# A change to a kernel

A Trainium2 kernel in raw Bass. Each change is traced through the code before it is run; then its result is given, and at the end why.

## The inputs

The reference program's inputs, by name, type and shape:

~~~text
L0_attn_x: float32 [8, 512, 128]
L0_attn_P_q: float32 [16, 128, 64]
L0_attn_P_k: float32 [16, 128, 64]
L0_attn_P_v: float32 [16, 128, 64]
L0_attn_P_o: float32 [16, 128, 64]
L0_ffn_Wqkv: float32 [6, 128, 3072]
L0_ffn_q_scale: float32 [6, 64]
L0_ffn_k_scale: float32 [6, 64]
L0_ffn_Wo: float32 [6, 1024, 128]
L0_ffn_ln_g: float32 [6, 128]
L0_ffn_ln_b: float32 [6, 128]
L0_ffn_W1: float32 [6, 128, 682]
L0_ffn_b1: float32 [6, 682]
L0_ffn_W2: float32 [6, 341, 128]
L0_ffn_b2: float32 [6, 128]
~~~

## The kernel

This version passes the check below. Parts that the changes do not touch are left out, as marked.

~~~python
from contextlib import ExitStack
import numpy as np
import concourse.bass as bass
from concourse import mybir
F32 = mybir.dt.float32
F32R = mybir.dt.float32r
BF16 = mybir.dt.bfloat16
ALU = mybir.AluOpType
ACT = mybir.ActivationFunctionType
AX = mybir.AxisListType
NB = 8
T = 512
D = 128
P = 128
MT = T // P
H = 16
DH = 64
DEPTH = 6
NI = DEPTH * NB
WIN = 32
G = 4
HG = H // G
CQ = HG * DH
# ... lines 24 to 27 left out
FCH = [(o, min(P, DI - o)) for o in range(0, DI, P)]
NF = len(FCH)
STEPS = H
NEG = -1e30
LN_EPS = 1e-5
def ge(engine, sem, count):
    if isinstance(count, int) and count <= 0:
        return
    engine.wait_ge(sem, count)
# ... lines 37 to 56 left out
def shifted_loads(sp, x_sh, X, batch, done):
    src, dst = tokens(X, batch).rearrange("p (m d) -> p m d", d=D), x_sh.rearrange("p (m d) -> p m d", d=D)
    half = D // 2
    sp.dma_start(dst[:, :, 0:half], src[:, :, 0:half]).then_inc(done, 16)
    sp.dma_start(dst[1:P, :, half:D], src[0:P - 1, :, half:D]).then_inc(done, 16)
    sp.dma_start(dst[0:1, 1:MT, half:D], src[P - 1:P, 0:MT - 1, half:D]).then_inc(done, 16)
def tokens(X, batch):
    return X[:, batch * T:(batch + 1) * T]
# ... lines 65 to 68 left out
def first_attention(nc, dram, X, ident, banks, w, A, S, X0, kept):
    with ExitStack() as ctx:
        sb = lambda name, shape, dt=F32: ctx.enter_context(nc.sbuf_tensor("f_" + name, shape, dt))
        sem = lambda name: ctx.enter_context(nc.semaphore("f_" + name))
# ... lines 73 to 91 left out
        raw = sb("raw", [P, G, 3 * CQ])
        st, ag = sb("st", [P, MT, 6]), sb("ag", [P, MT, 2])
        ve, rstd, mhalf = sb("ve", [P, MT]), sb("rstd", [P, MT]), sb("mhalf", [P, MT])
# ... lines 95 to 98 left out
        w_hi, w_lo, masks_made = (sem(n) for n in ("w_hi", "w_lo", "masks_made"))
        xh_ready, xl_ready = sem("xh_ready"), sem("xl_ready")
        y_ready, y_out = (sem(n) for n in ("y_ready", "y_out"))
# ... lines 102 to 104 left out
        sum_ready, stats_ready, aggr_ready, var_ready, rstd_ready, x_out = (sem(n) for n in ("sum_ready", "stats_ready", "aggr_ready", "var_ready", "rstd_ready", "x_out"))
        half_set, pad_made = sem("half_set"), sem("pad_made")
# ... lines 107 to 119 left out
        with nc.Block() as block:
            @block.sync
            def _(sp):
                sp.dma_start(xt_sb[:, 0, :], dram["xt"][:, 0:T]).then_inc(xt_loaded[0], 16)
                for dst, src, loaded in ((pw[0][:, :], "pq", wq_loaded), (pw[1][:, :], "pk", wk_loaded), (mask_f[:, :, :], "causal", mask_loaded),
                                         (pick_f[:, :, :], "pick", mask_loaded), (pw[2][:, :], "pv", wv_loaded)):
                    sp.dma_start(dst, dram[src]).then_inc(loaded, 16)
                sp.dma_start(xt_sb[:, 1, :], dram["xt"][:, T:2 * T]).then_inc(xt_loaded[1], 16)
                sp.dma_start(po_sb[:, :, :], dram["po"]).then_inc(wo_loaded, 16)
                sp.dma_start(X[:, :].rearrange("p (n d) -> p n d", d=D), dram["x"]).then_inc(x_loaded, 16)
                for dst, src in w.up_loads(dram, 0) + (w.down_load(dram, 0),) + (
                        (raw[:, :, :], dram["qkv"][0]), (w.scales[:, :, :], dram["scales"][0].partition_broadcast(P)),
                        (w.out[:, :, :], dram["wo"][0]), (A["tabs_c"][:, :, :, :], dram["rot_cos"]),
                        (A["tabs_s"][:, :, :, :], dram["rot_sin"]), (masks_f[:, :, :], dram["windows"])):
                    sp.dma_start(dst, src).then_inc(S["weights"], 16)
                for b in range(2, NB):
                    sp.wait_ge(xl_ready, b - 1)
                    sp.dma_start(xt_sb[:, b % 2, :], dram["xt"][:, b * T:(b + 1) * T]).then_inc(xt_loaded[b % 2], 16)
                for b in range(NB):
                    sp.wait_ge(x_out, b + 1)
                    sp.dma_start(tokens(X0, b), tokens(X, b)).then_inc(kept, 16)
                    if b == 0:
                        sp.wait_ge(pad_made, 1)
                        shifted_loads(sp, A["x_sh"], X, 0, S["x_loaded"])
                for done, count in ((x_loaded, 16), (wo_loaded, 16), (xt_loaded[0], 64), (xt_loaded[1], 64)):
                    sp.wait_ge(done, count)
            @block.tensor
            def _(pe):
                def step(b, j, odd):
# ... lines 149 to 171 left out
                    def projected():
                        if a:
# ... lines 174 to 178 left out
                            part, c = a.pos % 2, slice(a.pos // 2 * P, (a.pos // 2 + 1) * P)
# ... lines 180 to 223 left out
            def _(act):
                def high_w(n):
                    part, c = halves[n]
# ... lines 227 to 236 left out
                def step(b, j, odd):
# ... lines 238 to 241 left out
                    def projected():
                        if a:
                            pair, part = (a.k // 2) % 3, a.pos % 2
# ... lines 245 to 287 left out
            def _(pool):
                pool.memset(mhalf[:, :], -0.5).then_inc(half_set, 1)
                pool.memset(A["x_sh"][0:1, D // 2:D], 0.0).then_inc(pad_made, 1)
                pool.wait_ge(half_set, 1)
                def step(b, j, odd):
# ... lines 293 to 303 left out
                    def power(batch):
                        pool.wait_ge(var_ready, batch + 1)
                        pool.tensor_tensor(rstd[:, :], ve[:, :], mhalf[:, :], ALU.pow).then_inc(rstd_ready, 1)
# ... lines 307 to 312 left out
            def _(dve):
                def low_w(n):
                    part, c = halves[n]
                    dve.wait_ge(w_hi, (0, 2, 1, 3, 4, 5).index(n) + 1)
                    dve.tensor_tensor(wl[part][:, c], pw[part][:, c], wh[part][:, c].bitcast(F32), ALU.subtract).then_inc(w_lo, 1)
# ... lines 318 to 326 left out
                def step(b, j, odd):
# ... lines 328 to 331 left out
                    def maxima(turn):
                        if s:
                            for n, i, tile in tiles(s):
                                if n // 2 == turn:
                                    if n % 2 == 0:
                                        dve.wait_ge(logits_ready, 2 * s.k + turn + 1)
                                    ge(dve, exp_ready, 4 * (s.k - 2) + n + 1)
                                    dve.tensor_reduce(negmax[:, s.par, n:n + 1], p_s[tile % F_BANKS][:, 0:(i + 1) * P],
                                                      AX.X, ALU.max, negate=True).then_inc(max_ready, 1)
# ... lines 341 to 366 left out
                    def add(batch):
# ... lines 368 to 371 left out
                        dve.tensor_tensor(xn[:, :], tokens(X, batch), p_z[:, :], ALU.add).then_inc(sum_ready, 1)
                    def stats(batch):
                        dve.wait_ge(sum_ready, batch + 1)
                        statistics(dve, xn, st, ag, ve, stats_ready, aggr_ready, var_ready, batch)
# ... lines 376 to 396 left out
                    if 3 <= b < 7 and j == 1:
                        dve.wait_ge(S["w_hi"], b - 2)
                        low_weights(dve, A, raw[:, b - 3, :], b - 3).then_inc(S["w_lo"], 1)
# ... lines 400 to 405 left out
def statistics(dve, x, st, ag, ve, stats_ready, aggr_ready, var_ready, n):
    for i in range(MT):
        ins = dve.bn_stats(st[:, i, :], x[:, i * D:(i + 1) * D])
    ins.then_inc(stats_ready, 1)
    dve.wait_ge(stats_ready, n + 1)
    dve.memset(ve[:, :], 0.0)
    for i in range(MT):
        ins = dve.bn_aggr(ag[:, i, :], st[:, i, :])
    ins.then_inc(aggr_ready, 1)
    dve.wait_ge(aggr_ready, n + 1)
    dve.tensor_scalar(ve[:, :], ag[:, :, 1], LN_EPS, None, ALU.add).then_inc(var_ready, 1)
def normalise(dve, x, ag, rstd, rstd_ready, out, done, n):
    dve.wait_ge(rstd_ready, n + 1)
    for i in range(MT):
        ins = dve.tensor_scalar(out[:, i * D:(i + 1) * D], x[:, i * D:(i + 1) * D], ag[:, i, 0:1], rstd[:, i:i + 1],
                                ALU.subtract, ALU.mult)
    ins.then_inc(done, 1)
class Weights:
    def __init__(self, nc, ctx):
        sb = lambda name, shape: ctx.enter_context(nc.sbuf_tensor(name, shape, F32))
        self.scales = sb("w_scales", [P, 2, DH])
        self.out = sb("w_out", [P, 8, D])
        self.w1 = sb("w_w1", [P, 2 * DI])
        self.w2 = sb("w_w2", [P, 2, NF, D])
# ... lines 430 to 434 left out
NP = STEPS // 2
LAG_T, LAG_S, LAG_PT, LAG_O, LAG_Y = 2, 4, 6, 7, 7
P_BIAS, P_NORM, P_TURN, P_GATE, P_GATES, P_GELU, P_VALUES, P_X = 1, 1, 2, 3, 4, 5, 6, 7
# ... lines 438 to 447 left out
def prepared(n):
    if n == 0:
        return 0
    return n // NB + 1 if n % NB == 4 and n // NB + 1 < DEPTH else None
def layer_constants(nc, ctx):
    made = {}
    def sb(name, shape, dt=F32):
        made[name] = ctx.enter_context(nc.sbuf_tensor("a_" + name, shape, dt))
# ... lines 456 to 463 left out
def layer_buffers(nc, ctx, made):
    def sb(name, shape, dt=F32):
        made[name] = ctx.enter_context(nc.sbuf_tensor("a_" + name, shape, dt))
    sb("raw", [P, 2, 3 * CQ])
    sb("minus_half", [P, 4 * HG])
# ... lines 469 to 478 left out
    for n in ("V_even", "V_odd"):
        sb(n, [P, G, MT, CQ])
# ... lines 481 to 484 left out
    sb("PT", [P, 2, 8, P])
    sb("OT", [P, 2, 2, CQ])
    for n in ("w1h", "w1l"):
        sb(n, [P, 2, 2 * DI], F32R)
# ... lines 489 to 497 stand in the diff
    for n in ("gate", "h"):
        sb(n, [P, NF, T])
def layer_pads(nc, ctx, A):
    sem = lambda name: ctx.enter_context(nc.semaphore("c_" + name))
    zeroed, made = sem("zeroed"), sem("made")
    with nc.Block() as block:
        @block.gpsimd
        def _(pool):
            pool.memset(A["minus_half"][:, :], -0.5).then_inc(zeroed, 1)
            pool.memset(A["QK"][:, :, :, 0:WIN], 0.0).then_inc(zeroed, 1)
            pool.memset(A["PN"][:, :, :, :], 0.0).then_inc(zeroed, 1)
            pool.memset(A["h"][:, NF - 1, :], 1.0).then_inc(zeroed, 1)
            pool.wait_ge(zeroed, 4)
        @block.vector
        def _(dve):
            dve.memset(A["V_even"][0:WIN, :, 0, :], 0.0).then_inc(made, 1)
            dve.memset(A["f_sh"][0:1, D // 2:D], 0.0).then_inc(made, 1)
            dve.memset(A["gate"][:, NF - 1, :], 0.0).then_inc(made, 1)
            dve.wait_ge(made, 3)
def high_weights(act, A, raw, g):
    return act.activation(A["wh"][:, g, :], raw, ACT.Copy)
def low_weights(dve, A, raw, g):
    return dve.tensor_tensor(A["wl"][:, g, :], raw, A["wh"][:, g, :].bitcast(F32), ALU.subtract)
def rotation(dve, A, w, m):
    swap = lambda x: x.rearrange("p s (h f) -> p s h f", h=2)
# ... lines 523 to 529 stand in the diff
        A[n] for n in ("x_sh", "xh", "xl", "sq", "ssq", "ssqc", "rn", "u", "v", "r"))
    QK, V_even, V_odd, E, PN, negmax, esum, erec, PT, OT = (
        A[n] for n in ("QK", "V_even", "V_odd", "E", "PN", "negmax", "esum", "erec", "PT", "OT"))
# ... lines 533 to 544 stand in the diff
    def split_at(n, p):
        g = p // 2 - 1 if n % NB == NB - 1 and p in (2, 4, 6) else G - 1 if n % NB == 0 and n and p == 0 else None
        if g is None:
            return None
        last = n if g < G - 1 else n - 1
        layer = last // NB + 1
        return (layer, g, last * NP + 2 * g + 2) if layer < DEPTH else None
    up_column = lambda c, part: slice(DI * (1 - part) + FCH[c][0], DI * (1 - part) + FCH[c][0] + FCH[c][1])
    with nc.Block() as block:
        @block.sync
        def _(sp):
            moved = {}
            def move_values(a):
                name = f"v_moved{a.half}_{a.layer}"
                m = 2 * a.half
                sp.wait_ge(S["v_out"], a.k + 1)
                ge(sp, S[name], moved.get(name, 0))
                sp.dma_start(V_even[WIN:KW, a.g, m:m + 2, :], V_odd[0:64, a.g, m:m + 2, :]).then_inc(S[name], 16)
# ... lines 563 to 585 stand in the diff
                        load_raw(l, 0)
                        load_raw(l, 1)
                        ge(sp, S["rot"], MT * (l - 1))
                        sp.dma_start(w.scales[:, :, :], dram["scales"][l].partition_broadcast(P)).then_inc(S["scales"], 16)
                    if (i, p) in ((NB - 1, 3), (NB - 1, 5)):
                        load_raw(l, (p + 1) // 2)
                    if (i, p) == (2, 3):
                        sp.wait_ge(S["biased"], 2 * l)
                        sp.wait_ge(S["w1_lo"], l)
                        for dst, src in w.up_loads(dram, l):
                            sp.dma_start(dst, src).then_inc(S["w1"], 16)
                    if (i, p) == (3, 3):
                        ge(sp, S["down"], (l - 1) * NB)
                        dst, src = w.down_load(dram, l)
                        sp.dma_start(dst, src).then_inc(S["w2"], 16)
                for g in range(G):
                    back = n * NP + p - (2 * g + 2 + LAG_Y)
                    layer = back // (NB * NP) + 1
                    if back >= 0 and back % (NB * NP) == (NB - 1) * NP and layer < DEPTH:
                        sp.wait_ge(S["y"], back + 2 * g + 2)
                        ge(sp, S["wo"], 16 * (G * (layer - 1) + g))
                        sp.dma_start(w.out[:, 2 * g:2 * g + 2, :], dram["wo"][layer][:, 2 * g:2 * g + 2, :]).then_inc(S["wo"], 16)
# ... lines 608 to 613 stand in the diff
            sp.wait_ge(S["f_loaded"], 48 * NI)
            sp.wait_ge(S["wo"], 16 * G * (DEPTH - 1))
            for name in ("raw0", "raw1", "w1"):
                sp.wait_ge(S[name], 32 * (DEPTH - 1))
            for name in ("scales", "w2"):
                sp.wait_ge(S[name], 16 * (DEPTH - 1))
        @block.tensor
        def _(pe):
            def transpose_x(n):
# ... lines 623 to 626 left out
                for i in range(MT):
                    ins = pe.transpose(p_tb[:, i * P:(i + 1) * P], x_sh[:, i * P:(i + 1) * P], ident[:, :])
                ins.then_inc(S["xt"], 1)
            def turn(n):
                f = n - 2
                if 0 <= f < NI:
                    pe.wait_ge(S["normed"], f + 1)
                    ge(pe, S["h"], NF * f)
                    pe.wait_ge(S["qk_out0"], done(n, P_TURN, LAG_T))
# ... lines 636 to 642 stand in the diff
                    if bank is p_ta:
                        pe.wait_ge(S["qk_out0"], done(n, p, LAG_T))
                    else:
                        pe.wait_ge(S["pt_out1"], done(n, p, LAG_PT))
                    if part == 0:
                        if f % NB == 0 and c == 0:
# ... lines 649 to 659 stand in the diff
                    pe.matmul(bank[0:rows, :], w1h[:, l % 2, col], f_xl[:, :], start=False, stop=True).then_inc(S["up"], 1)
            def down(n):
                f = n - 3
                if 0 <= f < NI:
                    l = f // NB
                    if f % NB == 0:
# ... lines 666 to 672 stand in the diff
                            ins = pe.matmul(p_tb[:, i * P:(i + 1) * P], h[0:rows, c, i * P:(i + 1) * P], w.w2[0:rows, l % 2, c, :],
                                            start=(c + i == 0), stop=(c == NF - 1), skip_group_check=True)
                    ins.then_inc(S["down"], 1)
            def shifts(n):
                l = prepared(n)
                if l is not None:
                    ge(pe, S["w1"], 32 * l)
                    ge(pe, S["pt_out1"], done(n, P_BIAS, LAG_PT))
# ... lines 681 to 685 left out
                    ins.then_inc(S["shift"], 1)
            def project(n, p, mm):
                a = pair_at(n, p, 0)
                if a:
                    if p == 0 and mm == 0:
                        pe.wait_ge(S["xl"], n + 1)
                    if a.first and a.half == 0 and mm == 0:
                        pe.wait_ge(S["w_lo"], G * a.layer + a.g + 1)
# ... lines 694 to 711 left out
            def transpose_qk(n, p, mm):
                t = pair_at(n, p, LAG_T)
                if t:
                    f = n - 2
                    pe.wait_ge(S[f"r{mm}"], t.k + 1)
                    ge(pe, S[f"pt_out{mm}"], done(n, p - (mm == 0), LAG_PT))
                    if n == 0:
                        ge(pe, S[f"qk_out{mm}"], t.k)
                    if mm == 1:
                        if p in (P_GATE, P_GATES):
                            ge(pe, S["gate"], NF * f + 1 + (p == P_GATES) if f >= 0 else 0)
                        if p == P_VALUES:
# ... lines 724 to 730 stand in the diff
                    ins.then_inc(S[f"qkt{mm}"], 1)
            def transpose_probs(n, p, hp):
                t = pair_at(n, p, LAG_PT)
                if t:
                    f = n - 2
                    pe.wait_ge(S[f"pn{hp}"], t.k + 1)
# ... lines 737 to 745 stand in the diff
                            ge(pe, S["gate"], NF * (f + 1))
                        if p == P_VALUES:
# ... lines 748 to 754 stand in the diff
                        ins = pe.transpose(p_t[hp][:, i * P:(i + 1) * P], PN[:, t.par, 2 * hp + i // 2, first:first + P], ident[:, :])
                    ins.then_inc(S[f"pt{hp}"], 1)
            def outputs(n, p):
                a, o = pair_at(n, p, 0), pair_at(n, p, LAG_O)
                if o:
                    group = o.group - o.layer * NB * G
                    pe.wait_ge(S["pt_out0"], o.k + 1)
                    pe.wait_ge(S["pt_out1"], o.k + 1)
                    pe.wait_ge(S[f"v_moved{o.half}_{o.layer}"], (group + 1) * 32)
                    if o.half:
                        pe.wait_ge(S[f"v_moved0_{o.layer}"], (group + 1) * 32)
                    pe.wait_ge(S["v_out"], a.k if a else NI * NP)
# ... lines 767 to 776 left out
            def logits(n, p):
                s = pair_at(n, p, LAG_S)
                if s:
                    pe.wait_ge(S["qk_out0"], s.k + 1)
                    pe.wait_ge(S["qk_out1"], s.k + 1)
# ... lines 782 to 799 left out
            def output_projection(n, p):
                y = pair_at(n, p, LAG_Y)
                if y:
# ... lines 803 to 807 left out
                    for mm in range(2):
                        i = 2 * y.half + mm
                        for hp in range(2):
                            ins = pe.matmul(p_y[:, i * P:(i + 1) * P], OT[:, y.par, hp, mm * P:(mm + 1) * P],
                                            w.out[:, 2 * y.g + hp, :], start=(y.pos + hp == 0 and i == 0),
                                            stop=(y.g == G - 1 and hp == 1), skip_group_check=True)
                    ins.then_inc(S["y"], 1)
            def cycle(n, p):
                project(n, p, 0)
                transpose_probs(n, p, 1)
                outputs(n, p)
                logits(n, p)
# ... lines 820 to 850 stand in the diff
                act.wait_ge(S["xt"], n + 1)
                ge(act, S["v"], (n - 1) * NP)
                act.activation(xh[:, n % 2, :], p_tb[:, :], ACT.Copy).then_inc(S["xh"], 1)
            def turned(n):
                f = n - 2
                if 0 <= f < NI:
                    act.wait_ge(S["turned"], f + 1)
                    ge(act, S["up"], 2 * NF * f)
                    act.activation(f_xh[:, :], p_ta[:, :], ACT.Copy).then_inc(S["f_xh"], 1)
            def gate_out(n, c, bank):
                f = n - 2
                if 0 <= f < NI:
                    rows = FCH[c][1]
                    act.wait_ge(S["up"], 2 * NF * f + c + 1)
                    ge(act, S["h"], NF * (f - 1) + c + 1)
                    if c == 0 and f % NB == 0:
                        act.wait_ge(S["biased"], 2 * (f // NB + 1))
                    act.activation(gate[0:rows, c, :], bank[0:rows, :], ACT.Identity,
                                   bias=bias[0:rows, f // NB % 2, 2 * c:2 * c + 1]).then_inc(S["gate"], 1)
            def gelu(n):
                f = n - 2
                if 0 <= f < NI:
                    act.wait_ge(S["gate"], NF * (f + 1))
                    act.activation(gate[:, :, :], gate[:, :, :], ACT.Gelu).then_inc(S["gelu"], 1)
            def split_up(n):
                l = prepared(n)
                if l is not None:
                    ge(act, S["w1"], 32 * l)
                    ge(act, S["up"], 2 * NF * NB * (l - 1))
                    act.activation(w1h[:, l % 2, :], w.w1[:, :], ACT.Copy, scale=w.cols[:, 0:1]).then_inc(S["w1_hi"], 1)
            def split_qkv(n, p):
                split = split_at(n, p)
                if split:
                    layer, g, count = split
                    act.wait_ge(S["v"], count)
                    act.wait_ge(S[f"raw{g % 2}"], 16 * (2 * (layer - 1) + g // 2 + 1))
                    high_weights(act, A, raw[:, g % 2, :], g).then_inc(S["w_hi"], 1)
# ... lines 888 to 922 left out
            def exps(n, p, hp, turn):
                s = pair_at(n, p, LAG_S)
                if s:
                    act.wait_ge(S["max"], s.k + 1)
                    ge(act, S[f"pn{hp}"], s.k - 1)
                    for i in (2 * turn, 2 * turn + 1):
# ... lines 929 to 931 left out
                    if turn:
                        ins.then_inc(S[f"exp{hp}"], 1)
            def cycle(n, p):
                probs(n, p, 1)
# ... lines 936 to 967 stand in the diff
                a = pair_at(n, p, 0)
                if a:
                    pool.wait_ge(S["red"], a.k + 1)
                    ge(pool, S["r0"], a.k - 1)
                    pool.tensor_tensor(rn[:, a.par, :], ssqc[:, a.par, :], minus_half[:, :], ALU.pow).then_inc(S["rn"], 1)
# ... lines 973 to 993 left out
                                       ALU.mult).then_inc(S[f"r{mm}"], 1)
            def cycle(n, p):
                power(n, p)
                probs(n, p, 0)
# ... lines 998 to 1008 stand in the diff
                dve.wait_ge(S["xh"], n + 1)
                dve.tensor_tensor(xl[:, n % 2, :], p_tb[:, :], xh[:, n % 2, :].bitcast(F32), ALU.subtract).then_inc(S["xl"], 1)
            def turned(n):
                f = n - 2
                if 0 <= f < NI:
                    dve.wait_ge(S["f_xh"], f + 1)
                    ge(dve, S["up"], 2 * NF * f)
                    dve.tensor_tensor(f_xl[:, :], p_ta[:, :], f_xh[:, :].bitcast(F32), ALU.subtract).then_inc(S["f_xl"], 1)
            def product(n, c, bank):
                f = n - 2
                if 0 <= f < NI:
                    rows = FCH[c][1]
                    dve.wait_ge(S["up"], 2 * NF * f + NF + c + 1)
                    dve.wait_ge(S["gelu"], f + 1)
                    ge(dve, S["down"], f)
                    dve.scalar_tensor_tensor(h[0:rows, c, :], bank[0:rows, :], bias[0:rows, f // NB % 2, 2 * c + 1:2 * c + 2],
                                             gate[0:rows, c, :], ALU.add, ALU.mult).then_inc(S["h"], 1)
            def feed_forward_out(n):
                f = n - 3
                if 0 <= f < NI:
                    dve.wait_ge(S["down"], f + 1)
                    out = tokens(X, f % NB)
                    dve.tensor_tensor(out, out, p_tb[:, :], ALU.add).then_inc(S["f_out"], 1)
            def stats(n):
                f = n - 2
                if 0 <= f < NI:
                    dve.wait_ge(S["f_loaded"], 48 * (f + 1))
                    statistics(dve, f_sh, st, ag, ve, S["stats"], S["aggr"], S["var"], f)
            def norm(n):
                f = n - 2
                if 0 <= f < NI:
                    ge(dve, S["turned"], f)
                    normalise(dve, f_sh, ag, rstd, S["rstd"], f_xn[:, :], S["normed"], f)
            def split_up(n):
                l = prepared(n)
                if l is not None:
                    dve.wait_ge(S["w1_hi"], l + 1)
                    dve.scalar_tensor_tensor(w1l[:, l % 2, :], w.w1[:, :], w.cols[:, 0:1], w1h[:, l % 2, :].bitcast(F32), ALU.mult,
                                             ALU.subtract).then_inc(S["w1_lo"], 1)
            def biases(n):
                l = prepared(n)
                if l is not None:
                    dve.wait_ge(S["shift"], l + 1)
                    for rows, cols in ((P, slice(0, 2 * NF - 2)), (FCH[-1][1], slice(2 * NF - 2, 2 * NF))):
                        dve.tensor_tensor(bias[0:rows, l % 2, cols], w.cols[0:rows, 2 + cols.start:2 + cols.stop], p_tb[0:rows, cols],
                                          ALU.add).then_inc(S["biased"], 1)
            def split_qkv(n, p):
                split = split_at(n, p)
                if split:
                    layer, g, count = split
                    dve.wait_ge(S["w_hi"], G * layer + g + 1)
                    low_weights(dve, A, raw[:, g % 2, :], g).then_inc(S["w_lo"], 1)
# ... lines 1061 to 1088 left out
            def add(n, p):
                a = pair_at(n, p, 0)
                if a:
                    dve.wait_ge(S["u_rot"], 2 * a.k + 2)
                    dve.wait_ge(S["v_rot1"], a.k + 1)
                    dve.tensor_tensor(u[:, a.par, :], u[:, a.par, :], v[:, :], ALU.add).then_inc(S["u"], 1)
                    if n % NB == NB - 1 and a.layer + 1 < DEPTH and a.g == G - 1:
                        dve.wait_ge(S["scales"], 16 * (a.layer + 1))
                        for mm in range(2):
                            rotation(dve, A, w, 2 * a.half + mm).then_inc(S["rot"], 1)
            def norms(n, p):
                a = pair_at(n, p, 0)
                if a:
# ... lines 1102 to 1104 left out
                    dve.tensor_reduce(ssq[:, a.par, :], sq[:, :].rearrange("p (h f) -> p h f", f=DH), AX.X,
                                      ALU.add).then_inc(S["summed"], 1)
# ... lines 1107 to 1119 left out
            def residual(n):
                b = n - 1
                if 0 <= b < NI:
                    dve.wait_ge(S["y"], (b + 1) * NP)
                    if b == 0:
# ... lines 1125 to 1148 stand in the diff
                clamp(n, p)
                sines(n, p, 1)
                if p == P_NORM:
                    norm(n)
# ... lines 1153 to 1207 stand in the diff
        ident = ctx.enter_context(nc.sbuf_tensor("ident", [P, P], F32))
        psum = ctx.enter_context(nc.psum_tensor("bank", [P, 8, 512], F32))
        banks = [psum[:, i, :] for i in range(8)]
        X0 = nc.dram_tensor("x0_kept", (P, NB * T), F32).ap()
        ident_loaded = ctx.enter_context(nc.semaphore("ident_loaded"))
        with nc.Block() as block:
            @block.sync
            def _(sp):
                sp.dma_start(ident[:, :], dram["ident"]).then_inc(ident_loaded, 16)
                sp.wait_ge(ident_loaded, 16)
        with ExitStack() as inner:
            w = Weights(nc, inner)
            A = layer_constants(nc, inner)
            S = semaphores(nc, inner, "a_", LAYER_SEMS)
            kept = inner.enter_context(nc.semaphore("kept"))
# ... lines 1223 to 1230 stand in the diff
    seen = (q <= k) & (k <= q + WIN)
    windows = np.stack([np.concatenate([seen & (k >= WIN)] + [seen] * 3, 1), np.concatenate([seen] * 4, 1)], 1)
    half = np.arange(0, DH, 2, dtype=f)
    inv = f(1) / f(10000.0) ** (half / f(DH))
    t = np.arange(T, dtype=f)
    freqs = np.concatenate([t[:, None] * inv[None]] * 2, 1)
    base = (half + f(0.4 * DH)) / f(1.4 * DH)
    scale = base[None] ** ((t - f(T // 2)) / f(WIN // 2))[:, None]
# ... lines 1239 to 1251 left out
def kernel(**inputs):
# ... lines 1253 to 1257 left out
    wo = x[f + "Wo"].reshape(DEPTH, 8, P, D).transpose(0, 2, 1, 3)
    scales = np.stack([x[f + "q_scale"], x[f + "k_scale"]], 1)
    w2 = np.zeros((DEPTH, NF * P, D), np.float32)
# ... lines 1261 to 1279 left out
    dram = {n[3:]: nc.dram_tensor(n, a.shape, F32, kind="ExternalInput").ap() for n, a in arrays.items()}
# ... lines 1281 to 1285 left out
~~~

## The check

Each version is built for the chip and then run in the instruction-level simulator with its race detector on. The run must end, and the outputs must be finite and agree with the reference within bounds. A version can fail by a data race, a semaphore race, a deadlock, NaN or inf, wrong values, a read of memory that it has not written, or a refusal by the build. The simulator fills memory that was never written with NaN and refuses most reads of bytes that still belong to an earlier tile.

## Change 1, to the kernel above

~~~diff
--- before.py
+++ after.py
@@ -489,9 +489,11 @@
     sb("bias", [P, 2, 2 * NF])
     for n in ("f_sh", "f_xn"):
         sb(n, [P, T])
-    sb("st", [P, MT, 6])
-    sb("ag", [P, MT, 2])
-    for n in ("ve", "rstd"):
+    for n in ("st", "z_st"):
+        sb(n, [P, MT, 6])
+    for n in ("ag", "z_ag"):
+        sb(n, [P, MT, 2])
+    for n in ("ve", "rstd", "z_ve", "z_rstd"):
         sb(n, [P, MT])
     for n in ("f_xh", "f_xl"):
         sb(n, [P, T], F32R)
@@ -523,7 +525,7 @@
     dve.tensor_tensor(A["rot_c"][:, m, :, :], A["tabs_c"][:, m, :, :], w.scales[:, :, :], ALU.mult)
     return dve.tensor_tensor(swap(A["rot_s"][:, m, :, :]), swap(A["tabs_s"][:, m, :, :]), swap(w.scales[:, :, :])[:, :, ::-1, :],
                              ALU.mult)
-def all_layers(nc, X, ident, psum, banks, A, w, dram, S, kept):
+def all_layers(nc, X, X0, out, ident, psum, banks, A, w, dram, S, kept):
     raw, wh, wl, rot_c, rot_s, masks, ident_b, minus_half = (
         A[n] for n in ("raw", "wh", "wl", "rot_c", "rot_s", "masks", "ident_b", "minus_half"))
     x_sh, xh, xl, sq, ssq, ssqc, rn, u, v, r = (
@@ -533,12 +535,13 @@
     w1h, w1l, bias, f_sh, f_xn, f_xh, f_xl, gate, h = (
         A[n] for n in ("w1h", "w1l", "bias", "f_sh", "f_xn", "f_xh", "f_xl", "gate", "h"))
     st, ag, ve, rstd = (A[n] for n in ("st", "ag", "ve", "rstd"))
+    z_st, z_ag, z_ve, z_rstd = (A[n] for n in ("z_st", "z_ag", "z_ve", "z_rstd"))
     p_qk, p_vo, p_ta, p_tb, p_y = banks[0:2], banks[2], banks[5], banks[6], banks[7]
     p_t = (p_ta, p_tb)
     p_s = psum[:, 3:5, 0:4 * KW]
     def every_iteration(engine, cycle):
-        for n in range(NI + 3):
-            for p in range(NP):
+        for n in range(NI + 1):
+            for p in range(NP if n < NI else LAG_Y):
                 cycle(n, p)
     def done(n, p, lag):
         return max(0, min(n * NP + p - lag + 1, NI * NP))
@@ -563,23 +566,39 @@
                 later = slice(m + 1, min(m + 3, MT))
                 sp.dma_start(V_even[0:WIN, a.g, later, :], V_odd[KW:P, a.g, later.start - 1:later.stop - 1, :]).then_inc(S[name], 16)
                 moved[name] = moved.get(name, 0) + 32
+            def shift(b):
+                sp.wait_ge(S["x_out"], b + 1)
+                ge(sp, S["normed"], b)
+                shifted_loads(sp, f_sh, X, b % NB, S["f_loaded"])
+            def load_x0(b):
+                sp.wait_ge(S["w_lo"], G * DEPTH)
+                sp.wait_ge(kept, 16 * NB)
+                ge(sp, S[f"stored{b % 2}"], 16 * (b // 2))
+                sp.dma_start(raw[:, b % 2, 0:T], tokens(X0, b)).then_inc(S[f"x0_loaded{b % 2}"], 16)
+            def store(b):
+                sp.wait_ge(S["z_out"], b + 1)
+                ge(sp, S[f"stored{b % 2}"], 16 * (b // 2))
+                sp.dma_start(out[:, b * MT:(b + 1) * MT, :],
+                             raw[:, b % 2, 0:T].rearrange("p (n d) -> p n d", d=D)).then_inc(S[f"stored{b % 2}"], 16)
             def load_raw(layer, g):
                 sp.wait_ge(S["w_lo"], G * layer + max(0, g - 1))
                 ge(sp, S[f"raw{g % 2}"], 16 * (2 * (layer - 1) + g // 2))
                 sp.dma_start(raw[:, g % 2, :], dram["qkv"][layer][:, g, :]).then_inc(S[f"raw{g % 2}"], 16)
             def cycle(n, p):
+                if p == P_X and n:
+                    shift(n - 1)
                 a = pair_at(n, p, 0)
                 if a:
                     move_values(a)
-                f = n - 2
-                if p == 0 and 0 <= f < NI:
-                    sp.wait_ge(S["x_out"], f + 1)
-                    ge(sp, S["normed"], f)
-                    shifted_loads(sp, f_sh, X, f % NB, S["f_loaded"])
                 if p == 1 and 1 <= n < NI - 1:
                     sp.wait_ge(S["xt"], n + 1)
                     ge(sp, S["f_out"], n + 2 - NB)
                     shifted_loads(sp, x_sh, X, (n + 1) % NB, S["x_loaded"])
+                if n >= NI - 4:
+                    if p == 1:
+                        load_x0(n - NI + 4)
+                    if p == 4:
+                        store(n - NI + 4)
                 l, i = n // NB + 1, n % NB
                 if l < DEPTH:
                     if (i, p) == (1, 2):
@@ -608,6 +627,15 @@
             sp.wait_ge(S["xt"], 1)
             shifted_loads(sp, x_sh, X, 1, S["x_loaded"])
             every_iteration(sp, cycle)
+            shift(NI - 1)
+            load_x0(5)
+            store(5)
+            load_x0(6)
+            load_x0(7)
+            store(6)
+            store(7)
+            for name in ("stored0", "stored1", "x0_loaded0", "x0_loaded1"):
+                sp.wait_ge(S[name], 16 * NB // 2)
             for name, count in moved.items():
                 sp.wait_ge(S[name], count)
             sp.wait_ge(S["x_loaded"], 48 * NI)
@@ -636,7 +664,7 @@
                     for i in range(MT):
                         ins = pe.transpose(p_ta[:, i * P:(i + 1) * P], f_xn[:, i * P:(i + 1) * P], ident[:, :])
                     ins.then_inc(S["turned"], 1)
-            def up(n, p, c, part, bank):
+            def up(n, p, c, part, bank, tail=False):
                 f = n - 2
                 if 0 <= f < NI:
                     l = f // NB
@@ -649,11 +677,13 @@
                             pe.wait_ge(S["w1_lo"], l + 1)
                         pe.wait_ge(S["f_xl"], f + 1)
                         ge(pe, S["xl"], min(n, NI))
-                        ge(pe, S["gate"], NF * f + c)
+                        ge(pe, S["gate"], NF * f + (c // 2 if tail else c))
+                        if tail:
+                            pe.wait_ge(S["f_out"], f)
                     else:
                         pe.wait_ge(S["gate"], NF * (f + 1))
                         ge(pe, S["f_out"], f)
-                        ge(pe, S["h"], NF * f + c)
+                        ge(pe, S["h"], NF * f + (c // 2 if tail else c))
                     col, rows = up_column(c, part), FCH[c][1]
                     pe.matmul(bank[0:rows, :], w1h[:, l % 2, col], f_xh[:, :], start=True, stop=False)
                     pe.matmul(bank[0:rows, :], w1l[:, l % 2, col], f_xh[:, :], start=False, stop=False)
@@ -666,7 +696,7 @@
                         ge(pe, S["w2"], 16 * l)
                     pe.wait_ge(S["h"], NF * (f + 1))
                     pe.wait_ge(S["qk_out1"], done(n, P_GELU, LAG_T))
-                    ge(pe, S["gate"], NF * min(f + 2, NI))
+                    ge(pe, S["gate"], NF * (f + 2 if n < NI else f + 1))
                     for c in range(NF):
                         rows = FCH[c][1] + (c == NF - 1)
                         for i in range(MT):
@@ -724,7 +754,7 @@
                             ge(pe, S["h"], NF * f + 1 if f >= 0 else 0)
                         if p == P_X and n + 1 < NI:
                             pe.wait_ge(S["xl"], n + 2)
-                        if p == P_BIAS and prepared(n) is not None:
+                        if p == P_BIAS and n < NI and prepared(n) is not None:
                             pe.wait_ge(S["biased"], 2 * prepared(n) + 2)
                     for c in range(4):
                         ins = pe.transpose(p_t[mm][:, c * P:(c + 1) * P], r[:, t.par, mm * 512 + c * P:mm * 512 + (c + 1) * P], ident[:, :])
@@ -737,9 +767,9 @@
                     pe.wait_ge(S[f"qk_out{hp}"], done(n, p - hp, LAG_T))
                     if n == NI:
                         pe.wait_ge(S[f"pt_out{hp}"], t.k)
-                        if hp == 1 and p > P_GATE:
-                            pe.wait_ge(S["gate"], NF * f + p - P_GATE)
-                    if hp == 0:
+                        if hp == 1 and p == 1:
+                            pe.wait_ge(S["f_out"], f)
+                    if hp == 0 and n < NI:
                         if p == P_TURN:
                             ge(pe, S["f_xl"], f + 1)
                         if p == P_GATES:
@@ -748,7 +778,7 @@
                             ge(pe, S["h"], NF * f + 2 if f >= 0 else 0)
                         if p == P_X:
                             ge(pe, S["h"], NF * (f + 1))
-                    if hp == 1 and p == P_GELU + 1:
+                    if hp == 1 and p == P_GELU + 1 and n < NI:
                         ge(pe, S["f_out"], f)
                     for i in range(4):
                         first = KW if i % 2 else 0
@@ -820,31 +850,40 @@
                 transpose_qk(n, p, 0)
                 if p == P_BIAS:
                     shifts(n)
-                if p == P_GATE:
+                if p == P_GATE and n < NI:
                     up(n, p, 0, 0, p_tb)
                 if p == P_X and n + 1 < NI:
                     transpose_x(n + 1)
                 project(n, p, 1)
-                if p == P_TURN:
+                if p == P_TURN and n < NI:
                     turn(n)
-                if p == P_GATES:
+                if p == P_GATES and n < NI:
                     up(n, p, 1, 0, p_tb)
-                if p == P_VALUES:
+                if p == P_VALUES and n < NI:
                     up(n, p, 0, 1, p_tb)
                 if p == P_X:
                     up(n, p, 2, 1, p_ta)
                 values(n, p)
-                if p == P_GATES:
+                if p == P_GATES and n < NI:
                     up(n, p, 2, 0, p_ta)
-                if p == P_VALUES:
+                if p == P_VALUES and n < NI:
                     up(n, p, 1, 1, p_ta)
                 transpose_qk(n, p, 1)
                 output_projection(n, p)
                 transpose_probs(n, p, 0)
-                if p == P_GELU:
+                if p == (P_GELU if n < NI else 0):
                     down(n)
+            def last_feed_forward(f):
+                n = f + 2
+                turn(n)
+                for part in range(2):
+                    for c in range(NF):
+                        up(n, P_X, c, part, p_t[1 - c % 2], tail=True)
+                down(n + 1)
             transpose_x(0)
             every_iteration(pe, cycle)
+            last_feed_forward(NI - 2)
+            last_feed_forward(NI - 1)
         @block.scalar
         def _(act):
             def high_x(n):
@@ -936,32 +975,40 @@
                 outputs(n, p)
                 squares(n, p, 0)
                 queries_and_keys(n, p, 0)
-                if p == P_GATE:
+                if p == P_GATE and n < NI:
                     gate_out(n, 0, p_tb)
                 if p == P_X and n + 1 < NI:
                     high_x(n + 1)
                 squares(n, p, 1)
-                if p == P_TURN:
+                if p == P_TURN and n < NI:
                     turned(n)
-                if p == P_GATES:
+                if p == P_GATES and n < NI:
                     gate_out(n, 1, p_tb)
                 exps(n, p, 0, 0)
                 exps(n, p, 0, 1)
-                if p == P_GATES:
+                if p == P_GATES and n < NI:
                     gate_out(n, 2, p_ta)
                 queries_and_keys(n, p, 1)
                 values(n, p)
                 probs(n, p, 0)
                 exps(n, p, 1, 0)
                 exps(n, p, 1, 1)
-                if p == P_GELU:
+                if p == P_GELU and n < NI:
                     gelu(n)
-                if p == 0:
+                if p == 0 and n < NI:
                     split_up(n)
                 split_qkv(n, p)
+            def last_feed_forward(f):
+                n = f + 2
+                turned(n)
+                for c in range(NF):
+                    gate_out(n, c, p_t[1 - c % 2])
+                gelu(n)
             act.activation(A["first_exp"][:, :], minus_half[:, 0:1], ACT.Exp)
             high_x(0)
             every_iteration(act, cycle)
+            last_feed_forward(NI - 2)
+            last_feed_forward(NI - 1)
         @block.gpsimd
         def _(pool):
             def power(n, p):
@@ -998,11 +1045,21 @@
                 probs(n, p, 1)
                 units(n, p, 1)
                 units(n, p, 0)
-                f = n - 2
-                if p == 0 and 0 <= f < NI:
-                    pool.wait_ge(S["var"], f + 1)
-                    pool.tensor_tensor(rstd[:, :], ve[:, :], minus_half[:, 0:MT], ALU.pow).then_inc(S["rstd"], 1)
+                if p == 0 and n >= 2:
+                    deviation(n - 2)
+                if p == 2 and n >= NI - 4:
+                    last_deviation(n - NI + 4)
+            def deviation(f):
+                pool.wait_ge(S["var"], f + 1)
+                pool.tensor_tensor(rstd[:, :], ve[:, :], minus_half[:, 0:MT], ALU.pow).then_inc(S["rstd"], 1)
+            def last_deviation(b):
+                pool.wait_ge(S["z_var"], b + 1)
+                pool.tensor_tensor(z_rstd[:, :], z_ve[:, :], minus_half[:, 0:MT], ALU.pow).then_inc(S["z_rstd"], 1)
             every_iteration(pool, cycle)
+            last_deviation(5)
+            deviation(NI - 1)
+            last_deviation(6)
+            last_deviation(7)
         @block.vector
         def _(dve):
             def low_x(n):
@@ -1125,24 +1182,32 @@
                         dve.wait_ge(kept, 16 * NB)
                     out = tokens(X, b % NB)
                     dve.tensor_tensor(out, out, p_y[:, :], ALU.add).then_inc(S["x_out"], 1)
+            def last_stats(b):
+                dve.wait_ge(S[f"x0_loaded{b % 2}"], 16 * (b // 2 + 1))
+                dve.wait_ge(S["f_out"], NI - NB + b + 1)
+                dve.tensor_tensor(tokens(X, b), tokens(X, b), raw[:, b % 2, 0:T], ALU.add).then_inc(S["z_sum"], 1)
+                dve.wait_ge(S["z_sum"], b + 1)
+                statistics(dve, tokens(X, b), z_st, z_ag, z_ve, S["z_stats"], S["z_aggr"], S["z_var"], b)
+            def last_norm(b):
+                normalise(dve, tokens(X, b), z_ag, z_rstd, S["z_rstd"], raw[:, b % 2, 0:T], S["z_out"], b)
             def cycle(n, p):
                 if p == P_X:
                     residual(n)
                 maxima(n, p)
-                if p == P_VALUES:
+                if p == P_VALUES and n < NI:
                     product(n, 0, p_tb)
                 if p == P_X and n + 1 < NI:
                     low_x(n + 1)
                 cosines(n, p, 0)
-                if p == P_TURN:
+                if p == P_TURN and n < NI:
                     turned(n)
-                if p == P_VALUES:
+                if p == P_VALUES and n < NI:
                     product(n, 1, p_ta)
                 if p == P_X:
                     product(n, 2, p_ta)
                 sines(n, p, 0)
                 norms(n, p)
-                if p == P_BIAS:
+                if p == P_BIAS and n < NI:
                     split_up(n)
                     biases(n)
                 cosines(n, p, 1)
@@ -1153,55 +1218,40 @@
                 reciprocals(n, p, 0)
                 if p == 0:
                     stats(n)
-                if p == P_GELU:
+                if p == (P_GELU if n < NI else 0):
                     feed_forward_out(n)
+                if p == 3 and n >= NI - 4:
+                    last_norm(n - NI + 4)
                 reciprocals(n, p, 1)
                 add(n, p)
+                if p == 2 and n >= NI - 4:
+                    last_stats(n - NI + 4)
                 split_qkv(n, p)
             low_x(0)
             every_iteration(dve, cycle)
+            residual(NI)
+            turned(NI)
+            last_stats(5)
+            last_norm(5)
+            for c in range(NF):
+                product(NI, c, p_t[1 - c % 2])
+            stats(NI + 1)
+            norm(NI + 1)
+            feed_forward_out(NI + 1)
+            last_stats(6)
+            turned(NI + 1)
+            last_norm(6)
+            for c in range(NF):
+                product(NI + 1, c, p_t[1 - c % 2])
+            feed_forward_out(NI + 2)
+            last_stats(7)
+            last_norm(7)
 LAYER_SEMS = ("xt xh xl x_loaded f_loaded qk_out0 qk_out1 pt0 pt1 pt_out0 pt_out1 v_out o_out o y pn0 pn1 exp0 exp1 logits r0 r1 "
               "qkt0 qkt1 sq0 sq1 qk v max red u u_rot rec0 rec1 rn v_rot0 v_rot1 summed x_out weights w_hi w_lo raw0 raw1 scales "
-              "wo w1 w2 w1_hi w1_lo shift biased rot normed turned f_xh f_xl up gate gelu h down f_out var rstd stats "
+              "x0_loaded0 x0_loaded1 stored0 stored1 z_sum z_stats z_aggr z_var z_rstd z_out wo w1 w2 w1_hi w1_lo shift biased rot normed turned f_xh f_xl up gate gelu h down f_out var rstd stats "
               "aggr").split() + [f"v_moved{i}_{layer}" for i in range(2) for layer in range(DEPTH)]
 def semaphores(nc, ctx, prefix, names):
     return {n: ctx.enter_context(nc.semaphore(prefix + n)) for n in names}
-def last_norm(nc, X, X0, out):
-    with ExitStack() as ctx:
-        sb = lambda name, shape: ctx.enter_context(nc.sbuf_tensor("n_" + name, shape, F32))
-        sem = lambda name: ctx.enter_context(nc.semaphore("n_" + name))
-        y, x0 = sb("y", [P, NB, T]), sb("x0", [P, NB, T])
-        x0_loaded, sum_ready = sem("x0_loaded"), sem("sum_ready")
-        st, ag = sb("st", [P, NB, MT, 6]), sb("ag", [P, NB, MT, 2])
-        ve, rstd, minus_half = sb("ve", [P, NB, MT]), sb("rstd", [P, NB, MT]), sb("minus_half", [P, MT])
-        stats_ready, aggr_ready, var_ready, rstd_ready, y_ready, half_set, stored = (
-            sem(n) for n in ("stats_ready", "aggr_ready", "var_ready", "rstd_ready", "y_ready", "half_set", "stored"))
-        with nc.Block() as block:
-            @block.vector
-            def _(dve):
-                for b in range(NB + 1):
-                    if b < NB:
-                        dve.wait_ge(x0_loaded, 16)
-                        dve.tensor_tensor(X[:, b * T:(b + 1) * T], X[:, b * T:(b + 1) * T], x0[:, b, :],
-                                          ALU.add).then_inc(sum_ready, 1)
-                        dve.wait_ge(sum_ready, b + 1)
-                        statistics(dve, X[:, b * T:(b + 1) * T], st[:, b], ag[:, b], ve[:, b], stats_ready, aggr_ready, var_ready, b)
-                    if b:
-                        normalise(dve, X[:, (b - 1) * T:b * T], ag[:, b - 1], rstd[:, b - 1], rstd_ready, y[:, b - 1, :], y_ready, b - 1)
-            @block.gpsimd
-            def _(pool):
-                pool.memset(minus_half[:, :], -0.5).then_inc(half_set, 1)
-                pool.wait_ge(half_set, 1)
-                for b in range(NB):
-                    pool.wait_ge(var_ready, b + 1)
-                    pool.tensor_tensor(rstd[:, b, :], ve[:, b, :], minus_half[:, :], ALU.pow).then_inc(rstd_ready, 1)
-            @block.sync
-            def _(sp):
-                sp.dma_start(x0[:, :, :], X0.rearrange("p (b t) -> p b t", b=NB)).then_inc(x0_loaded, 16)
-                for b in range(NB):
-                    sp.wait_ge(y_ready, b + 1)
-                    sp.dma_start(out[:, b * MT:(b + 1) * MT, :], y[:, b, :].rearrange("p (n d) -> p n d", d=D)).then_inc(stored, 16)
-                sp.wait_ge(stored, 16 * NB)
 def build(nc, dram, out):
     with ExitStack() as ctx:
         X = ctx.enter_context(nc.sbuf_tensor("X", [P, NB * T], F32))
@@ -1223,8 +1273,7 @@
             first_attention(nc, dram, X, ident, banks, w, A, S, X0, kept)
             layer_buffers(nc, inner, A)
             layer_pads(nc, inner, A)
-            all_layers(nc, X, ident, psum, banks, A, w, dram, S, kept)
-        last_norm(nc, X, X0, out)
+            all_layers(nc, X, X0, out, ident, psum, banks, A, w, dram, S, kept)
 def tables():
     f = np.float32
     q, k = np.arange(P)[:, None] % 64, np.arange(KW)[None]
~~~

### Trace

1. Hunks in order.
   - `layer_buffers` adds `z_st`, `z_ag`, `z_ve`, `z_rstd`.
   - `all_layers` gains `X0, out`.
   - `every_iteration` runs n = 0..NI, and p stops below LAG_Y when n = NI.
   - sync gains `shift`, `load_x0`, `store` (raw, f_sh, `x0_loaded0/1`, `stored0/1`) and a tail.
   - PE `up` gains `tail`, and `down` changes its `gate` count.
   - `transpose_qk` and `transpose_probs` change their guards.
   - The PE cycle moves `down` to p = 0 at n = NI, and `last_feed_forward` is added.
   - Act, Pool and DVE get guards at n < NI and tails. DVE gains `last_stats` and `last_norm`, and moves `feed_forward_out` to p = 0 at n = NI.
   - Semaphore names are added, and the old `last_norm` function and its call are removed.

2. Numbers: DEPTH = 6 and NB = 8, so NI = 48. NP = 8, so there are 384 pairs. The old loop ran n = 0..50 with all p. The new loop ends with n = 48, p = 0..6. The body of `pair_at` is left out. Its meaning follows from `back = n * NP + p - (2 * g + 2 + LAG_Y)` and from `done`, which counts n*NP + p - lag + 1: stage `lag` at (n, p) treats pair n*8 + p - lag. The last output projection (lag 7) is pair 383 at (48, 6), so the shortened loop still covers every pair.

3. New buffers: z_st is written by bn_stats, z_ag by bn_aggr, z_ve by memset and tensor_scalar, and z_rstd by Pool, each before its reader. The growth is 4·6·4 + 4·2·4 + 2·16 = 160 bytes per partition, while the old function's buffers disappear. Space raises no concern.

4. Is raw free for `load_x0(0)` at (44, 1)? It waits for `w_lo` ≥ G*DEPTH = 24. The first attention gives 4 and layers 1 to 5 give 20; the last comes from `split_at(40, 0)`: g = 3, last = 39, layer 5. `low_weights` follows `w_hi`, so both readers of raw are finished. `kept` ≥ 128 covers the writes of X0.

5. Reuse of raw slots: `load_x0(2)` waits for `stored0` ≥ 16, which `store(0)` raises after `z_out` ≥ 1. `x0_loaded0` therefore receives its second 16 only after DVE has passed its first wait. The same order holds for b = 7, where `stored1` ≥ 48 is required.

6. Does `last_stats` touch X too early? At (44, 2) it needs `f_out` ≥ 41, and `feed_forward_out(44)` (f = 41) comes only at p = 5, so f = 40 is the last one finished: count 41. This is met. At (48, 2), b = 4 needs 45, and f = 44 was added at (47, 5). Batch 40's f_sh loads feed the chain to that `f_out`, so its X readers are done.

7. `shift(n - 1)` at (n, 7) waits for `x_out` ≥ n. `residual(n)` runs first in DVE's cycle (n, 7) and needs `y` ≥ n*8, reached at PE (n, 6). `normed` ≥ n - 1 comes from `norm(n)` at p = 1. The values moved at (n, 7) are needed by `outputs` only at lag 7, so no cycle forms there. `shift(47)` follows the loop and DVE calls `residual(NI)` after it.

8. Pool order: z_var b is raised at DVE (n, 2), awaited by Pool at (n, 2), and `last_norm` runs at (n, 3). In the tail Pool takes 5, then deviation 47, 6, 7. DVE calls last_stats(5), stats(NI + 1), last_stats(6), last_stats(7), in the same order.

9. The moved `down`: `if p == (P_GELU if n < NI else 0): down(n)`. At n = 48 it is the last call of PE's cycle (48, 0), with f = 45. Its waits, taken one by one:
   - `h` ≥ NF*46 is met by `product(47, 2, p_ta)`.
   - `gate` is now `NF * (f + 1)` = NF*46, met by iteration 47.
   - `pe.wait_ge(S["qk_out1"], done(n, P_GELU, LAG_T))` is an unchanged line. done(48, 5, 2) = min(384 + 5 - 2 + 1, 384) = 384.

10. Can `qk_out1` be 384 there? One count belongs to each pair: `logits` waits for `qk_out1` ≥ s.k + 1. The copy for pair k needs `qkt1`, raised by PE's `transpose_qk(n, p, 1)`, where `t = pair_at(n, p, LAG_T)`. At (48, 0) the pair is 384 + 0 - 2 = 382, so at most 383 counts can have been raised. Pair 383 is transposed at (48, 1), which lies behind the wait in PE's own stream.

11. Does the lag reading hold up? `transpose_probs(48, 1, 1)` opens PE's cycle (48, 1) with `done(n, p - hp, LAG_T)` = done(48, 0, 2) = 383: before that cycle's `transpose_qk`, exactly 383 copies are asked for. `turn` at p = 2 waits for done(n, 2, 2) = n*8 + 1 after its own cycle's `transpose_qk(n, 2, 0)`, which handles pair n*8. Both agree with step 10. At an ordinary trip, n = 20, `down` at p = 5 asks for 160 + 4 = 164 after pair 163 was transposed in that same cycle, which is met. Only n = 48 combines the old P_GELU count with an issue at p = 0.

12. Could anything else raise `qk_out1`? The act body that does so is left out, but it is `queries_and_keys(n, p, 1)`, tied to `qkt1` of the same pair; the added tails contain no such call. The Trainium skill states that each engine has its own instruction stream and that they synchronise only through semaphores. PE's pull-ahead of weight loads does not carry a later transpose past this wait, since matmuls keep program order. Act waits for the missing `qkt1`, DVE waits for `down` ≥ 46 in `feed_forward_out(48)` at p = 0, and PE waits for act.

13. Remaining places. In the tail `up`, p_t[1 - c % 2] alternates p_tb, p_ta, p_tb. The guard `c // 2` asks that chunk 0's bank has been read before chunk 2 reuses it, as `gate` or `h` ≥ NF*f + 1, while `f_out` ≥ f frees p_tb from the previous `down`. The tail `down(n + 1)` with n = 48, 49 also asks for 384, which would hold once pair 383 had been transposed. These places lie behind the stall.

14. Weighing: the raw, X and statistics hand-offs close by their waits. The `qk_out1` count in `down(48)` cannot be met on any schedule, because its last increment, on act, needs a transpose that follows it on PE. The forecast is that the run stops near the end of iteration 48, p = 0, with PE, act and DVE waiting on one another; no earlier fault is found in the printed lines.

Verdict before the run: it deadlocks (chance of passing: 4 in 100).

### Result

The version deadlocked.

~~~text
DeadlockException: Deadlock detected!
simulate(): machine quiescent with 6 timeline(s) still parked — deadlock:
  Core 0: ACT waits for PE, PE waits for ACT.
  Core 0: ACT is stuck at I-69102 (EventSemaphore, just before kernel.py:932): a_pt1 (Sem109) is 379 and must be >= 380. PE I-52559 (Matmult, kernel.py:785) would add 1, but comes 18 instructions after I-52539, where PE is stuck; 4 more instructions would add to it.
  Core 0: PE is stuck at I-52539 (EventSemaphore, just before kernel.py:703): a_qk_out1 (Sem107) is 383 and must be >= 384. ACT I-69120 (Activation, kernel.py:953) would add 1, but comes 13 instructions after I-69102, where ACT is stuck.
  Core 0: PL is stuck at I-75831 (EventSemaphore, just before kernel.py:1027): a_rec1 (Sem134) is 380 and must be >= 381. DVE I-89036 (Reciprocal, kernel.py:1176) would add 1, but comes 2 instructions after I-89033, where DVE is stuck; 3 more instructions would add to it.
  Core 0: SP is stuck at I-12211 (EventSemaphore, just before kernel.py:581): a_z_out (Sem155) is 4 and must be >= 5. DVE I-89087 (TensorScalarPtr, kernel.py:420) would add 1, but comes 39 instructions after I-89033, where DVE is stuck; 3 more instructions would add to it.
  Core 0: DVE is stuck at I-89033 (TensorTensor, kernel.py:1088): a_down (Sem172) is 45 and must be >= 46. PE I-52551 (Matmult, kernel.py:703) would add 1, but comes 12 instructions after I-52539, where PE is stuck; 2 more instructions would add to it.
~~~

## Trying a fix

Steps 9 and 10 found this fault: `down(48)` now runs at p = 0 but keeps `done(n, P_GELU, LAG_T)`. The message shows PE's a_qk_out1 at 383, needing 384. A repair can supply done(48, 0, 2) = 383, counting pair 382's copy, the last reader of `p_tb`.

~~~diff
--- before.py
+++ after.py
@@ -696,5 +696,5 @@
                         ge(pe, S["w2"], 16 * l)
                     pe.wait_ge(S["h"], NF * (f + 1))
-                    pe.wait_ge(S["qk_out1"], done(n, P_GELU, LAG_T))
+                    pe.wait_ge(S["qk_out1"], done(n, P_GELU if n < NI else 0, LAG_T))
                     ge(pe, S["gate"], NF * (f + 2 if n < NI else f + 1))
                     for c in range(NF):
~~~

At n = 48 the wait becomes 383, already reached, and pair 382's copy out of `p_tb` is still counted. PE then frees DVE, Pool and ACT. Calls of `down` at n = 49 and 50 still ask for 384, and `transpose_probs(48, 1, 1)` waits for `f_out` before reusing `p_tb`. The tail was never run on PE, so a hidden fault there is the main risk; its printed waits close. Chance of passing: 88 in 100.

The patched version passed the check.

The run confirms the count: the simulator finishes with outputs within bounds (the patched version was not run on a chip). The patch cures the fault, adding no order: at n = 48 the wait still covers the copy of pair 382 out of `p_tb`, and other trips keep their count. Nothing of the change is given up, and the printed lines show no other place to mend.

## Why change 1 failed

The rule comes from code and message: a wait may not need an increment that depends, even through another engine, on a later instruction of the waiting engine. Here ACT raises the count, but its copy needs the transpose of pair 383, which PE issues after the wait. Before the change, `down(48)` ran at p = 5, after pair 383 had been transposed, so the same count could be met. A chip would hang too, since the Trainium skill lists unsatisfiable semaphore waits as a cause of hangs (not run).

The trace in hindsight. The forecast was right, for the right cause; steps 9 and 10 decided it.

Step 12 is false in "Act waits for the missing `qkt1`": ACT is parked at I-69102 on `a_pt1`, 13 instructions before I-69120. Step 14 is false in "with PE, act and DVE waiting on one another": the cycle is PE and ACT; DVE waits for `a_down`, and neither of the two is shown waiting on it. Step 1 is false in giving Pool guards at n < NI: the diff gives Pool only `n >= 2` and `n >= NI - 4` and a tail, which does not touch the verdict.

Step 2 inferred `pair_at`, and step 12 and the fix the ACT body that copies out of `p_tb`, from left-out lines; the count of 383 bears out the lag reading. The patched version's pass settles the hand-offs of steps 4 to 8 and 13 for the simulator.

To carry over. When a call moves to an earlier slot of a software pipeline, recompute every wait count inside it that names the old slot, and check that the increment reaching that count, on whichever engine, does not depend on an instruction behind the wait on the waiting engine.
